# Dense query transposes with quadrant copies into a pre-zeroed block-diagonal query buffer

A Trainium2 kernel in raw Bass, reviewed for correctness before it was run.

## The reference

~~~python
import numpy as np
import jax
import jax.numpy as jnp
def _softmax(x, axis=-1):
    return jax.nn.softmax(x, axis=axis)
def _gelu(x):
    return jax.nn.gelu(x, approximate=True)
def _silu(x):
    return jax.nn.silu(x)
def _sigmoid(x):
    return jax.nn.sigmoid(x)
def _layernorm(x, axis=-1, eps=1e-05):
    m = jnp.mean(x, axis=axis, keepdims=True)
    v = jnp.var(x, axis=axis, keepdims=True)
    return (x - m) / jnp.sqrt(v + eps)
def _scatter_add(tgt, idx, src, axis=0):
    return tgt.at[idx].add(src)
def _segment_sum(src, seg, n):
    return jax.ops.segment_sum(src, seg, n)
kernel_name = 'mk_xattn_ffn_d1_seqx_r8_50bb1d'
def setup_inputs(seed: int=0):
    np.random.seed(seed)
    _w = jnp.asarray
    def _rec_inputs():
        import jax
        import jax.numpy as jnp
        _rk = jax.random.key(seed)
        x = -0.000125 + 0.9999 * jax.random.normal(jax.random.fold_in(_rk, 1), (64, 64, 256), jnp.float32)
        _lenS = 64 - jax.random.randint(jax.random.fold_in(_rk, 7), (64,), 0, max(1, 64 // 4) + 1, jnp.int32)
        _lenS2 = 64 - jax.random.randint(jax.random.fold_in(_rk, 8), (64,), 0, max(1, 64 // 4) + 1, jnp.int32)
        _ctx_2048P = jax.random.normal(jax.random.fold_in(_rk, 11), (64, 16, 256), jnp.float32)
        _ctx_2048c = jax.random.dirichlet(jax.random.fold_in(_rk, 511), 0.3 * jnp.ones((16,), jnp.float32), (64, 64))
        _ctx_2048t = jnp.einsum('bsk,bkd->bsd', _ctx_2048c, _ctx_2048P)
        _ctx_2048t = _ctx_2048t * jax.lax.rsqrt(jnp.mean(jnp.square(_ctx_2048t)) + 1e-12) * 0.953939
        ctx_2048 = 1.72703e-05 + 1.00003 * (_ctx_2048t + 0.3 * jax.random.normal(jax.random.fold_in(_rk, 611), (64, 64, 256), jnp.float32))
        return (x, ctx_2048)
    x, ctx_2048 = _rec_inputs()
    def _L0_xattn_setup():
        import jax, jax.numpy as jnp
        import numpy as np
        DIM = 256
        NH = 16
        HD = DIM // NH
        EPS = 1e-06
        IMG_LEN = 257
        def rms_norm(x, w, eps=EPS):
            xf = x.astype(jnp.float32)
            y = xf * jax.lax.rsqrt(jnp.mean(xf * xf, axis=-1, keepdims=True) + eps)
            return y.astype(x.dtype) * w
        def linear(x, w, b):
            return jnp.einsum('blc,oc->blo', x, w) + b
        def attention(q, k, v):
            scale = 1.0 / jnp.sqrt(jnp.asarray(HD, q.dtype))
            scores = jnp.einsum('bqhd,bkhd->bhqk', q, k) * scale
            probs = jax.nn.softmax(scores, axis=-1)
            return jnp.einsum('bhqk,bkhd->bqhd', probs, v)
        key = jax.random.key(seed)
        ks = jax.random.split(key, 12)
        B, L = (2, 1024)
        s = 0.02
        inp = {'x': jax.random.normal(ks[0], (B, L, DIM), jnp.float32), 'context': jax.random.normal(ks[1], (B, 769, DIM), jnp.float32), 'q_w': jax.random.normal(ks[2], (DIM, DIM), jnp.float32) * s, 'q_b': jnp.zeros((DIM,), jnp.float32), 'k_w': jax.random.normal(ks[3], (DIM, DIM), jnp.float32) * s, 'k_b': jnp.zeros((DIM,), jnp.float32), 'v_w': jax.random.normal(ks[4], (DIM, DIM), jnp.float32) * s, 'v_b': jnp.zeros((DIM,), jnp.float32), 'k_img_w': jax.random.normal(ks[5], (DIM, DIM), jnp.float32) * s, 'k_img_b': jnp.zeros((DIM,), jnp.float32), 'v_img_w': jax.random.normal(ks[6], (DIM, DIM), jnp.float32) * s, 'v_img_b': jnp.zeros((DIM,), jnp.float32), 'o_w': jax.random.normal(ks[7], (DIM, DIM), jnp.float32) * s, 'o_b': jnp.zeros((DIM,), jnp.float32), 'norm_q_w': jnp.ones((DIM,), jnp.float32), 'norm_k_w': jnp.ones((DIM,), jnp.float32), 'norm_k_img_w': jnp.ones((DIM,), jnp.float32)}
        return inp
    _L0_xattn_all = _L0_xattn_setup()
    _L0_xattn_in = {k: v for k, v in _L0_xattn_all.items() if k in ('q_w', 'q_b', 'k_w', 'k_b', 'v_w', 'v_b', 'k_img_w', 'k_img_b', 'v_img_w', 'v_img_b', 'o_w', 'o_b', 'norm_q_w', 'norm_k_w', 'norm_k_img_w')}
    del _L0_xattn_all
    def _L0_ffn_setup():
        import jax, jax.numpy as jnp
        import numpy as np
        TOP_K = 2
        key = jax.random.key(seed)
        k1, k2, k3, k4 = jax.random.split(key, 4)
        B, S, H, I, E = (2, 128, 256, 176, 8)
        hidden_states = jax.random.normal(k1, (B, S, H), dtype=jnp.float32)
        gate_w = jax.random.normal(k2, (E, H), dtype=jnp.float32) * (1.0 / np.sqrt(H))
        w1 = jax.random.normal(k3, (E, 2 * I, H), dtype=jnp.float32) * (1.0 / np.sqrt(H))
        w2 = jax.random.normal(k4, (E, H, I), dtype=jnp.float32) * (1.0 / np.sqrt(I))
        return {'hidden_states': hidden_states, 'gate_w': gate_w, 'w1': w1, 'w2': w2}
    _L0_ffn_all = _L0_ffn_setup()
    _L0_ffn_in = {k: v for k, v in _L0_ffn_all.items() if k in ('gate_w', 'w1', 'w2')}
    del _L0_ffn_all
    return {'x': x, 'ctx_2048': ctx_2048, 'L0_xattn_q_w': _L0_xattn_in['q_w'], 'L0_xattn_q_b': _L0_xattn_in['q_b'], 'L0_xattn_k_w': _L0_xattn_in['k_w'], 'L0_xattn_k_b': _L0_xattn_in['k_b'], 'L0_xattn_v_w': _L0_xattn_in['v_w'], 'L0_xattn_v_b': _L0_xattn_in['v_b'], 'L0_xattn_k_img_w': _L0_xattn_in['k_img_w'], 'L0_xattn_k_img_b': _L0_xattn_in['k_img_b'], 'L0_xattn_v_img_w': _L0_xattn_in['v_img_w'], 'L0_xattn_v_img_b': _L0_xattn_in['v_img_b'], 'L0_xattn_o_w': _L0_xattn_in['o_w'], 'L0_xattn_o_b': _L0_xattn_in['o_b'], 'L0_xattn_norm_q_w': _L0_xattn_in['norm_q_w'], 'L0_xattn_norm_k_w': _L0_xattn_in['norm_k_w'], 'L0_xattn_norm_k_img_w': _L0_xattn_in['norm_k_img_w'], 'L0_ffn_gate_w': _L0_ffn_in['gate_w'], 'L0_ffn_w1': _L0_ffn_in['w1'], 'L0_ffn_w2': _L0_ffn_in['w2']}
def reference(x, ctx_2048, L0_xattn_q_w, L0_xattn_q_b, L0_xattn_k_w, L0_xattn_k_b, L0_xattn_v_w, L0_xattn_v_b, L0_xattn_k_img_w, L0_xattn_k_img_b, L0_xattn_v_img_w, L0_xattn_v_img_b, L0_xattn_o_w, L0_xattn_o_b, L0_xattn_norm_q_w, L0_xattn_norm_k_w, L0_xattn_norm_k_img_w, L0_ffn_gate_w, L0_ffn_w1, L0_ffn_w2):
    import jax
    import jax.numpy as jnp
    def _L0_xattn_ref(x, context, q_w, q_b, k_w, k_b, v_w, v_b, k_img_w, k_img_b, v_img_w, v_img_b, o_w, o_b, norm_q_w, norm_k_w, norm_k_img_w):
        import jax, jax.numpy as jnp
        import numpy as np
        DIM = 256
        NH = 16
        HD = DIM // NH
        EPS = 1e-06
        IMG_LEN = 257
        def rms_norm(x, w, eps=EPS):
            xf = x.astype(jnp.float32)
            y = xf * jax.lax.rsqrt(jnp.mean(xf * xf, axis=-1, keepdims=True) + eps)
            return y.astype(x.dtype) * w
        def linear(x, w, b):
            return jnp.einsum('blc,oc->blo', x, w) + b
        def attention(q, k, v):
            scale = 1.0 / jnp.sqrt(jnp.asarray(HD, q.dtype))
            scores = jnp.einsum('bqhd,bkhd->bhqk', q, k) * scale
            probs = jax.nn.softmax(scores, axis=-1)
            return jnp.einsum('bhqk,bkhd->bqhd', probs, v)
        B, L, _ = x.shape
        ctx_img = context[:, :IMG_LEN]
        ctx_txt = context[:, IMG_LEN:]
        q = rms_norm(linear(x, q_w, q_b), norm_q_w).reshape(B, L, NH, HD)
        k = rms_norm(linear(ctx_txt, k_w, k_b), norm_k_w).reshape(B, -1, NH, HD)
        v = linear(ctx_txt, v_w, v_b).reshape(B, -1, NH, HD)
        k_img = rms_norm(linear(ctx_img, k_img_w, k_img_b), norm_k_img_w).reshape(B, -1, NH, HD)
        v_img = linear(ctx_img, v_img_w, v_img_b).reshape(B, -1, NH, HD)
        img_x = attention(q, k_img, v_img)
        txt_x = attention(q, k, v)
        out = (txt_x + img_x).reshape(B, L, DIM)
        return linear(out, o_w, o_b)
    def _L0_ffn_ref(hidden_states, gate_w, w1, w2):
        import jax, jax.numpy as jnp
        import numpy as np
        TOP_K = 2
        B, S, H = hidden_states.shape
        E = gate_w.shape[0]
        T = B * S
        x = hidden_states.reshape(T, H)
        logits = jnp.einsum('th,eh->te', x, gate_w)
        probs = jax.nn.softmax(logits, axis=-1)
        topw, sel = jax.lax.top_k(probs, TOP_K)
        topw = topw / jnp.sum(topw, axis=-1, keepdims=True)
        combine = jnp.zeros((T, E), dtype=x.dtype).at[jnp.arange(T)[:, None], sel].add(topw)
        gate_up = jnp.einsum('th,eoh->eto', x, w1)
        g, u = jnp.split(gate_up, 2, axis=-1)
        act = jax.nn.silu(g) * u
        expert_out = jnp.einsum('eti,ehi->eth', act, w2)
        out = jnp.einsum('eth,te->th', expert_out, combine)
        return out.reshape(B, S, H)
    x = x + _L0_xattn_ref(_layernorm(x, axis=-1), ctx_2048, L0_xattn_q_w, L0_xattn_q_b, L0_xattn_k_w, L0_xattn_k_b, L0_xattn_v_w, L0_xattn_v_b, L0_xattn_k_img_w, L0_xattn_k_img_b, L0_xattn_v_img_w, L0_xattn_v_img_b, L0_xattn_o_w, L0_xattn_o_b, L0_xattn_norm_q_w, L0_xattn_norm_k_w, L0_xattn_norm_k_img_w)
    x = x + _L0_ffn_ref(_layernorm(x, axis=-1), L0_ffn_gate_w, L0_ffn_w1, L0_ffn_w2)
    return x
_drawn_inputs = setup_inputs
def setup_inputs(seed=0):
    import zlib
    import numpy as np
    out = dict(_drawn_inputs(seed))
    spreads = {'L0_xattn_q_b': (0.0, 0.289),
     'L0_xattn_k_b': (0.0, 0.1),
     'L0_xattn_v_b': (0.0, 0.1),
     'L0_xattn_k_img_b': (0.0, 0.797),
     'L0_xattn_v_img_b': (0.0, 0.1),
     'L0_xattn_o_b': (0.0, 0.1),
     'L0_xattn_norm_q_w': (1.0, 0.6),
     'L0_xattn_norm_k_w': (1.0, 0.2),
     'L0_xattn_norm_k_img_w': (1.0, 0.6)}
    factors = {}
    for name, (base, spread) in spreads.items():
        noise = np.random.default_rng([zlib.crc32(name.encode()), seed]).standard_normal(out[name].shape)
        drawn = base * np.exp(spread * noise) if base else spread * noise
        out[name] = jnp.asarray(drawn.astype(out[name].dtype))
    for name, factor in factors.items():
        out[name] = (out[name] * factor).astype(out[name].dtype)
    return out
~~~

## The kernel before

This version passed the check below.

Parts that the change does not touch are left out, as marked.

~~~python
from contextlib import ExitStack
import numpy as np
import concourse.bass as bass
from concourse import mybir
ALU = mybir.AluOpType
ACT = mybir.ActivationFunctionType
AX = mybir.AxisListType
F32 = mybir.dt.float32
F32R = mybir.dt.float32r
F16 = mybir.dt.float16
BF16 = mybir.dt.bfloat16
I32 = mybir.dt.int32
U32 = mybir.dt.uint32
P = 128
B, L, D = 64, 64, 256
NH, HD = 16, 16
NE, FI = 8, 176
KC = D // P
NB = P // L
T = B * L
NT = T // P
NPAIR = NH // 2
NQ = NPAIR // KC
QC = P + 2 * HD
QN = NPAIR * QC
KX = D + HD
VW = HD + 1
IMG_LEN = 257
assert L <= IMG_LEN
REG = T + P
ROWS = NE * REG + P
ROW = D + 2
NSLOT = 72
RING = 8
assert NSLOT * P >= 2 * T + NE * (P - 1) - P + 1 and NSLOT % RING == 0
EW = 2 * KC * FI + 2 * D
FA, FB = P, FI - P
WS = NE * EW // NT
assert WS * NT == NE * EW
SKEW = 4
LAST = NT + 7
class Tile:
    def __init__(self, j, s):
# ... lines 44 to 49 left out
        self.twins = j * 2 + s // 2
def need(eng, sem, value):
    if isinstance(value, int) and value <= 0:
        return
    eng.wait_ge(sem, value)
def need_alone(eng, passed, sem, value):
    need(eng, sem, value)
    if not isinstance(value, int):
        eng.sem_inc(passed, 1)
def build(nc, x, ctx_t, w_proj, w_exp, w_gate, bias, norm_q, norm_k, out):
    sorted_rows = nc.dram_tensor("sorted_rows", (ROWS, ROW), F32, kind="Internal").ap()
    expert_out = nc.dram_tensor("expert_out", (2 * T, D), F32, kind="Internal").ap()
# ... lines 62 to 64 left out
def build_in(nc, stack, x, ctx_t, w_proj, w_exp, w_gate, bias, norm_q, norm_k, out,
             sorted_rows, expert_out):
    def sb(name, shape, dt):
        return stack.enter_context(nc.sbuf_tensor(name, shape, dt))
    def sem(name):
        return stack.enter_context(nc.semaphore(name))
    bank = stack.enter_context(nc.psum_tensor("bank", [P, 8, 512], F32))
# ... lines 72 to 104 left out
    square = sb("square", [P, 2, D], BF16)
    sumsq = sb("sumsq", [P, 2, 2], F32)
    ms_eps = sb("ms_eps", [P, 2, 2], F32)
    r_qk = sb("r_qk", [P, 2, 2], F32)
    v_sb = sb("v_sb", [P, 2, 2, NPAIR, VW], F32)
    v_bd = sb("v_bd", [P, 2, NB, 2, NPAIR * VW], F32)
    qp_h = sb("qp_h", [P, 2, NB, KC, NQ, L], F16)
    qp_l = sb("qp_l", [P, 2, NB, KC, NQ, L], F16)
    late = sb("late", [P, 4096], F32)
    qn = late[:, 0:QN]
    kn = late[:, QN:QN + 2 * 2 * KX].rearrange("p (b x) -> p b x", b=2)
    kp = late[:, QN + 4 * KX:QN + 4 * KX + 4 * 2 * P].bitcast(F16).rearrange(
        "p (u n b c q l) -> p u n b c q l", u=2, n=2, b=NB, c=KC, q=2)
    row_max = sb("row_max", [P, 2, NH], F32)
    neg_max = sb("neg_max", [P, 2, 2 * NH], BF16)
    neg_max_t = sb("neg_max_t", [2 * NH, 2, P], BF16)
    probs = sb("probs", [P, 2, NB * NPAIR * L], F32)
    wp_f = probs[:, :, :].rearrange("p a b -> p (a b)")
    r_sum = sb("r_sum", [P, 2, NH], F32)
    att = sb("att", [P, 2, NH, HD], F32)
    at_h = sb("at_h", [P, 2, KC, P], F32R)
# ... lines 126 to 167 left out
    cum_of = cum_of.rearrange("p (e f) -> p e f", e=NE)
    cum = cum.rearrange("p (a e) -> p a e", a=2)
    tiles_i, count_i, pad_at = tiles_i.bitcast(I32), count_i.bitcast(I32), pad_at.bitcast(I32)
    fin_in = [we[:, n * 4 * D:(n + 1) * 4 * D].bitcast(F32).rearrange("p (k m d) -> p k m d", k=2, m=2)
              for we in (we_h, we_l) for n in range(NT // 4)]
    def flat(t):
        return t.rearrange("p q l -> p (q l)")
    def k_parts(t, part):
        return kp[:, t.par, part].rearrange("p b c q l -> p (c q) b l")
    def q_part(dst, t, c):
        return dst[:, t.par, :, c, :, :].rearrange("p b g l -> p g b l")
    x_first, x_second, x_third, x_rest = sem("x_first"), sem("x_second"), sem("x_third"), sem("x_rest")
    w_loaded = [sem("w_qk_loaded"), sem("w_vo_loaded")]
    bias_loaded, norms_loaded, gate_w_loaded = sem("bias_loaded"), sem("norms_loaded"), sem("gate_w_loaded")
    ctx_loaded = [sem(f"ctx_loaded{p}") for p in range(2)]
    we_loaded = [sem(f"we_loaded{p}") for p in range(2)]
    v_spread = [sem(f"v_spread{p}") for p in range(2)]
    row_sent = [sem(f"row_sent{s}") for s in range(SKEW)]
    pads_sent = sem("pads_sent")
    sp_passed, pool_passed, dve_passed, pe_passed = (sem(n) for n in ("sp_passed", "pool_passed", "dve_passed", "pe_passed"))
    pool_setup = sem("pool_setup")
    dve_setup = sem("dve_setup")
    w_hi_ready, bias_parts_ready = sem("w_hi_ready"), sem("bias_parts_ready")
    names = """ln1_stats ln1_mean ln1_veps ln1_rstd ln1_shift xn_ready x_transposed xt_h_ready xt_l_ready
        ct_h_ready ct_ready k_projected projected v_ready q_squared k_squared qk_veps qk_rstd qn_ready kn_ready
        k_transposed k_h_ready k_l_ready q0_transposed q0_h_ready q0_l_ready q1_transposed
        q1_h_ready q1_l_ready max_scored max_found neg_hi_ready neg_max_ready
        neg_max_transposed neg_max_t_ready scored probs_ready weighed sum_inverted att_ready
        att_transposed at_h_ready at_l_ready o_projected x1_ready ln2_stats ln2_mean ln2_veps
        ln2_rstd row_ready row2_ready h_transposed ht_ready gated logit_ready we_h_ready we_ready ids_set""".split()
    S = {n: sem(n) for n in names}
    pair_names = "tops no_ready gap_ready choice_ready e_gap_ready routed counts_ready place_ready filled_new place_sel place_sum place_set weight_set1 weight_set2 weight_set3".split()
    R = {n: sem(n) for n in pair_names}
    plan = sem("plan")
    hs_loaded = [sem(f"hs_loaded{r}") for r in range(RING)]
    y_sent = [sem(f"y_sent{r}") for r in range(4)]
    names2 = """h2_transposed h2_h_ready h2_l_ready gate_up silu_ready act_ready act_transposed
        au_h_ready au_l_ready y_done y_ready""".split()
    F = {n: sem(n) for n in names2}
# ... lines 207 to 217 left out
    SETUP_POOL = 21
    SETUP_DVE = 10
    SETUP_DVE_QK = 8
    WQK = 2 * KC * D
    def send_pads(eng, first):
        eng.wait_ge(plan, 1)
        for e in range(first, NE, 2):
            at = eng.value_load(pad_at[0:1, e:e + 1], min_val=0, max_val=NE * REG)
            eng.dma_start(sorted_rows[bass.ds(at, P), :], pad_rows[:, :]).then_inc(pads_sent, 16)
    @block.sync
    def _(sp):
# ... lines 229 to 293 left out
    def _(pool):
# ... lines 295 to 372 left out
        def weights(a, b, pp):
            need_alone(pool, pool_passed, R["e_gap_ready"], a.pair + 1)
            need_alone(pool, pool_passed, S["row2_ready"], b.n + 1)
            w = row[:, :, a.slot:a.slot + 2, D + 1:D + 2].rearrange("p k m d -> p k (m d)")
            pool.tensor_scalar(one_e[:, :], e_gap[:, pp, :], 1.0, 1.0, ALU.mult, ALU.add).then_inc(R["weight_set1"], 1)
            need_alone(pool, pool_passed, R["weight_set1"], a.pair + 1)
            pool.tensor_tensor(w[:, 0, :], one_e[:, :], one_neg[:, :], ALU.pow).then_inc(R["weight_set2"], 1)
            need_alone(pool, pool_passed, R["weight_set2"], a.pair + 1)
            pool.tensor_tensor(w[:, 1, :], e_gap[:, pp, :], w[:, 0, :], ALU.mult).then_inc(R["weight_set3"], 1)
        def send(t):
            need_alone(pool, pool_passed, S["row2_ready"], t.n + 1)
# ... lines 384 to 402 left out
            if Tile(j, s - 7).live:
                send(Tile(j, s - 7))
            if Tile(j, s - 3).live:
                ln2(Tile(j, s - 3))
            if Tile(j, s).live:
                split_weights(Tile(j, s))
        ln1(Tile(0, 0))
        split_ctx(Tile(0, 0))
        ln1(Tile(0, 1))
        turns_sp(pool, turn)
        def send_y(j, r):
            need_alone(pool, pool_passed, F["y_ready"], j * RING + r + 1)
            pool.indirect_dma_start(
                expert_out, bass.IndirectOffsetOnAxis(ap=hs[:, r, D:D + 1].bitcast(U32), axis=0),
                y_sb[:, r % 4, :], None, bounds_check=2 * T - 1, oob_is_err=False
            ).then_inc(y_sent[r % 4], 16)
        with pool.Fori(0, NSLOT // RING) as j:
            for r in range(RING):
                send_y(j, r)
    @block.scalar
    def _(act):
# ... lines 424 to 429 left out
            act.wait_ge(S["ln1_shift"], t.n + 1)
            need(act, S["x_transposed"], t.n - 1)
            act.activation(xn[:, t.par, :], x1[:, t.at, :], ACT.Identity, bias=shift[:, t.par, :],
                           scale=rstd[:, t.par, :]).then_inc(S["xn_ready"], 1)
        def k_hi(t):
            act.wait_ge(S["k_transposed"], t.n + 1)
            need(act, S["scored"], t.n - 1)
            act.copy(k_parts(t, 0), kq_bank.rearrange("p (x b l) -> p x b l", b=NB, l=L)
                     ).then_inc(S["k_h_ready"], 1)
        def q_hi(t, c, src):
            act.wait_ge(S[f"q{c}_transposed"], t.n + 1)
            need(act, S["scored"], t.n - 1)
            act.copy(q_part(qp_h, t, c), src.rearrange("p (g b l) -> p g b l", g=NQ, b=NB)
                     ).then_inc(S[f"q{c}_h_ready"], 1)
        def row_copy(t):
            act.wait_ge(S["row_ready"], t.n + 1)
            if t.quads_ok:
                act.wait_ge(row_sent[t.slot], t.quad * 32)
            act.copy(row[:, 1, t.slot, 0:D], row[:, 0, t.slot, 0:D]).then_inc(S["row2_ready"], 1)
        def neg_max_rows(t):
            act.wait_ge(S["neg_max_transposed"], t.n + 1)
            need(act, S["scored"], t.n - 1)
            act.copy(neg_max_t[:, t.par, :], mo_bank[0:2 * NH, 0:P // 2].bitcast(BF16)
# ... lines 453 to 485 left out
        def k_scale(t):
# ... lines 487 to 490 left out
            act.activation(dst, k_bank[:, 0:D].rearrange("p (g q d) -> p q g d", g=NPAIR, q=2), ACT.Copy,
                           scale=r_qk[:, t.par, 1:2]).then_inc(S["kn_ready"], 1)
        def logits_copy(t):
            act.wait_ge(S["gated"], t.n + 1)
            if t.choice is not None:
                act.wait_ge(R["no_ready"], t.choice)
            act.copy(logit[:, t.par, :], av_bank[:, 0:NE]).then_inc(S["logit_ready"], 1)
        def counts_copy(pair, used):
            act.wait_ge(R["routed"], pair + 1)
            if used:
                act.wait_ge(R["filled_new"], pair)
                act.wait_ge(R["place_ready"], pair)
            act.copy(counts[:, :], kq_bank[:, 0:3 * NE]).then_inc(R["counts_ready"], 1)
        def gap_exp(pair, pp):
            act.wait_ge(R["gap_ready"], pair + 1)
            act.activation(e_gap[:, pp, :], gap[:, pp, :], ACT.Exp).then_inc(R["e_gap_ready"], 1)
        def turn(j, s):
# ... lines 508 to 514 left out
            if s % 2 == 1 and tile(7).live:
                gap_exp(tile(7).pair, (s - 7) // 2 % 2)
            if tile(0).live:
                xt_hi(tile(0))
            if tile(1).live:
                k_hi(tile(1))
            if tile(-1).live:
                ln1_norm(tile(-1))
            if tile(1).live:
                q_hi(tile(1), 0, kq_bank)
            if tile(0).live:
                squares(tile(0))
            if tile(2).live:
                neg_max_rows(tile(2))
            if tile(1).live:
                q_hi(tile(1), 1, tr_bank)
            if tile(3).live:
                att_hi(tile(3))
            if tile(0).live:
                v_copy(tile(0))
            if tile(4).live:
                row_copy(tile(4))
            if tile(0).live:
                k_scale(tile(0))
            if s % 2 == 0 and tile(6).live:
# ... lines 540 to 554 left out
        act.wait_ge(bias_loaded, 16)
        act.copy(bias_hl[:, :].rearrange("r (m d) -> r m d", m=4), bias_f).then_inc(bias_parts_ready, 1)
        act.wait_ge(pool_setup, SETUP_POOL)
        act.activation(bias_f, bias_f, ACT.Copy, scale=zero_one[:, 1:2]).then_inc(bias_parts_ready, 1)
# ... lines 559 to 573 left out
        def au_hi(m, p):
            act.wait_ge(F["act_transposed"], m + 1)
            need(act, F["y_done"], m - 1)
            act.copy(au_h[:, p, 0, :], bank[:, 4 + p, 0:P]).then_inc(F["au_h_ready"], 1)
            act.copy(au_h[0:FB, p, 1, :], bank[0:FB, 4 + p, P:2 * P]).then_inc(F["au_h_ready"], 1)
        def y_copy(m, r, reuse, q):
            act.wait_ge(F["y_done"], m + 1)
            if reuse is not None:
                act.wait_ge(y_sent[r], reuse)
            act.copy(y_sb[:, r, :], bank[:, 6 + q, 0:D]).then_inc(F["y_ready"], 1)
        def turn2(j, r, static):
            i = j * RING + r
# ... lines 586 to 601 left out
    def _(dve):
        done = [0]
        def setup(ins):
            done[0] += 1
            ins.then_inc(dve_setup, 1)
        def after():
            dve.wait_ge(dve_setup, done[0])
        bias_h4 = bias_hl[:, :].rearrange("r (m d) -> r m d", m=4)
        setup(dve.memset(ones_row_f[:, :], 1.0))
        setup(dve.memset(v_sb[:, :, :, :, :], 1.0))
        setup(dve.memset(v_bd[:, :, :, :, :], 0.0))
        setup(dve.memset(late[:, 0:QN + 4 * KX], 0.0))
        after()
        setup(dve.tensor_copy(ones_row[:, :], ones_row_f[:, :]))
        def split_lo(n):
            dve.wait_ge(w_hi_ready, n + 1)
            setup(dve.tensor_tensor(wp_l[:, 2 * n:2 * n + 2, :, :].rearrange("p m c n -> p (m c n)"),
                                    wp_f[:, n * WQK:(n + 1) * WQK],
                                    wp_h[:, 2 * n:2 * n + 2, :, :].rearrange("p m c n -> p (m c n)").bitcast(F32),
                                    ALU.subtract))
        def split_biases():
# ... lines 623 to 630 left out
        def ln1_stats(t, loaded):
            if loaded is not None:
                dve.wait_ge(loaded, 32 if loaded is x_rest else 16)
            dve.bn_stats(stats[:, t.par, :], x1[:, t.at, :]).then_inc(S["ln1_stats"], 1)
        def ln1_mean(t):
            need(dve, S["xn_ready"], t.n - 1)
            need_alone(dve, dve_passed, S["ln1_stats"], t.n + 1)
            dve.bn_aggr(mean_var[:, t.par, :], stats[:, t.par, :]).then_inc(S["ln1_mean"], 1)
        def xt_lo(t):
            dve.wait_ge(S["xt_h_ready"], t.n + 1)
            need(dve, S["projected"], t.n - 1)
            dve.tensor_tensor(xt_l[:, t.par, :, :], tr_bank[:, 0:D].rearrange("p (c n) -> p c n", c=KC),
                              xt_h[:, t.par, :, :].bitcast(F32), ALU.subtract).then_inc(S["xt_l_ready"], 1)
        def k_lo(t):
            dve.wait_ge(S["k_h_ready"], t.n + 1)
            need(dve, S["scored"], t.n - 1)
            dve.tensor_tensor(k_parts(t, 1), kq_bank.rearrange("p (x b l) -> p x b l", b=NB, l=L), k_parts(t, 0), ALU.subtract).then_inc(S["k_l_ready"], 1)
        def q_lo(t, c, src):
            dve.wait_ge(S[f"q{c}_h_ready"], t.n + 1)
            need(dve, S["scored"], t.n - 1)
            dve.tensor_tensor(q_part(qp_l, t, c), src.rearrange("p (g b l) -> p g b l", g=NQ, b=NB), q_part(qp_h, t, c), ALU.subtract).then_inc(S[f"q{c}_l_ready"], 1)
        def find_max(t):
            dve.wait_ge(S["max_scored"], t.n + 1)
            dve.tensor_reduce(row_max[:, t.par, :], score_bank.rearrange("p (h k) -> p h k", h=NH),
                              AX.X, ALU.max).then_inc(S["max_found"], 1)
        def neg_max_hi(t):
            dve.wait_ge(S["max_found"], t.n + 1)
            need(dve, S["neg_max_transposed"], t.n - 1)
            dve.tensor_scalar(neg_max[:, t.par, 0:NH], row_max[:, t.par, :], -1.0, None, ALU.mult
                              ).then_inc(S["neg_hi_ready"], 1)
        def neg_max_lo(t):
            dve.wait_ge(S["neg_hi_ready"], t.n + 1)
            dve.scalar_tensor_tensor(neg_max[:, t.par, NH:2 * NH], row_max[:, t.par, :], -1.0,
                                     neg_max[:, t.par, 0:NH], ALU.mult, ALU.subtract
                                     ).then_inc(S["neg_max_ready"], 1)
        def invert_sums(t):
            dve.wait_ge(S["weighed"], t.n + 1)
            v = av_bank[:, 0:NH * VW].rearrange("p (h d) -> p h d", h=NH)
            dve.reciprocal(r_sum[:, t.par, :], v[:, :, HD:VW].rearrange("p h d -> p (h d)")).then_inc(S["sum_inverted"], 1)
        def normalise(t):
            v = av_bank[:, 0:NH * VW].rearrange("p (h d) -> p h d", h=NH)
# ... lines 672 to 675 left out
                              ).then_inc(S["att_ready"], 1)
        def att_lo(t):
            dve.wait_ge(S["at_h_ready"], t.n + 1)
            need(dve, S["o_projected"], t.n - 1)
            dve.tensor_tensor(at_l[:, t.par, :, :], av_bank[:, 0:D].rearrange("p (c n) -> p c n", c=KC),
                              at_h[:, t.par, :, :].bitcast(F32), ALU.subtract).then_inc(S["at_l_ready"], 1)
        def q_scale(t):
            dve.wait_ge(S["qk_rstd"], t.n + 1)
            dve.wait_ge(S["v_ready"], t.n + 1)
            need(dve, S["q1_transposed"], t.n)
            dst = qn.rearrange("p (g x) -> p g x", x=QC)[:, :, 0:2 * HD]
            src, norm = (a.rearrange("p (g y) -> p g y", g=NPAIR) for a in (qv_bank[:, 0:D], qk_norm[:, :]))
            dve.scalar_tensor_tensor(dst, src, r_qk[:, t.par, 0:1], norm, ALU.mult, ALU.mult).then_inc(S["qn_ready"], 1)
        def residual(t):
            dve.wait_ge(S["o_projected"], t.n + 1)
            dve.tensor_tensor(x1[:, t.at, :], mo_bank[:, 0:D], x1[:, t.at, :], ALU.add).then_inc(S["x1_ready"], 1)
            need_alone(dve, dve_passed, S["x1_ready"], t.n + 1)
            dve.bn_stats(stats2[:, t.par, :], x1[:, t.at, :]).then_inc(S["ln2_stats"], 1)
            need(dve, S["row_ready"], t.n - 1)
            need_alone(dve, dve_passed, S["ln2_stats"], t.n + 1)
            dve.bn_aggr(mean_var2[:, t.par, :], stats2[:, t.par, :]).then_inc(S["ln2_mean"], 1)
        def ln2_norm(t):
# ... lines 698 to 700 left out
            dve.tensor_scalar(row[:, 0, t.slot, 0:D], x1[:, t.at, :], mean_var2[:, t.par, 0:1], rstd2[:, t.par, :],
                              ALU.subtract, ALU.mult).then_inc(S["row_ready"], 1)
        def choose(a, b, pp):
            need_alone(dve, dve_passed, S["logit_ready"], b.n + 1)
# ... lines 705 to 707 left out
            for m in range(2):
                dve.max_index(top8_no[:, m, :], top8[:, m, :], logit[:, m, :]).then_inc(R["no_ready"], 1)
            dve.tensor_tensor(gap[:, pp, :], top8[:, :, 1], top8[:, :, 0], ALU.subtract).then_inc(R["gap_ready"], 1)
            dve.wait_ge(R["no_ready"], a.pair * 3 + 2)
            dve.tensor_copy(top_no[:, :, :], top8_no[:, :, 0:2]).then_inc(R["no_ready"], 1)
            dve.wait_ge(R["no_ready"], a.pair * 3 + 3)
            for k in range(2):
                dve.tensor_tensor(chosen[:, pp, k, :, :], expert_no[:, :].unsqueeze(1).to_broadcast([P, 2, NE]),
                                  top_no[:, :, k:k + 1].to_broadcast([P, 2, NE]), ALU.is_equal
                                  ).then_inc(R["choice_ready"], 1)
            dve.wait_ge(R["choice_ready"], a.pair * 3 + 2)
            dve.tensor_tensor(chosen_b[:, pp, :, :], chosen[:, pp, 0, :, :], chosen[:, pp, 1, :, :], ALU.add
                              ).then_inc(R["choice_ready"], 1)
        def route(a, b, pp):
            dve.wait_ge(R["counts_ready"], a.pair + 1)
            dve.tensor_tensor(place[:, :, :], counts[:, 0:2 * NE].rearrange("p (m e) -> p m e", m=2),
                              filled[:, :].unsqueeze(1).to_broadcast([P, 2, NE]), ALU.add
# ... lines 725 to 728 left out
            dve.tensor_tensor(place_of[:, :, :, :], chosen[:, pp, :, :, :],
                              place[:, :, :].unsqueeze(1).to_broadcast([P, 2, 2, NE]), ALU.mult
                              ).then_inc(R["place_sel"], 1)
            dve.wait_ge(R["place_sel"], a.pair + 1)
            dve.tensor_reduce(place_f[:, :, :], place_of[:, :, :, :], AX.X, ALU.add).then_inc(R["place_sum"], 1)
            dve.wait_ge(R["place_sum"], a.pair + 1)
            if a.sent is not None:
                dve.wait_ge(row_sent[a.slot], a.sent)
                dve.wait_ge(row_sent[b.slot], a.sent)
            dve.tensor_copy(place_i[:, pp, :, :], place_f[:, :, :]).then_inc(R["place_set"], 1)
        def turn(j, s):
# ... lines 740 to 759 left out
            if tile(3).live:
                invert_sums(tile(3))
            if tile(2).live:
                neg_max_lo(tile(2))
            if tile(3).live:
                normalise(tile(3))
            if ahead:
                ln1_mean(ahead)
            if tile(1).live:
                q_lo(tile(1), 0, kq_bank)
            if tile(4).live:
                ln2_norm(tile(4))
            if s % 2 == 0 and tile(6).live:
                choose(tile(6), tile(5), (s - 6) // 2 % 2)
            if s % 2 == 1 and tile(7).live:
                route(tile(7), tile(6), (s - 7) // 2 % 2)
            if tile(1).live:
                q_lo(tile(1), 1, tr_bank)
            if tile(3).live:
                att_lo(tile(3))
            if tile(0).live:
                q_scale(tile(0))
            if tile(3).live:
                residual(tile(3))
        for n in range(2):
            t = Tile(0, n)
            t.at = n
# ... lines 787 to 795 left out
        steps = [0]
        def step(ins):
            steps[0] += 1
            ins.then_inc(plan, 1)
        def stepped():
            dve.wait_ge(plan, steps[0])
# ... lines 802 to 835 left out
        def gate_mult(m, p, r):
            dve.wait_ge(F["silu_ready"], m + 1)
            need(dve, F["act_transposed"], m - 1)
            dve.scalar_tensor_tensor(act_u[:, p, :], silu_g[:, p, :], hs[:, r, D + 1:D + 2], bank[:, 2 + p, FI:2 * FI],
                                     ALU.mult, ALU.mult).then_inc(F["act_ready"], 1)
        def au_lo(m, p):
            dve.wait_ge(F["au_h_ready"], m * 2 + 2)
            need(dve, F["y_done"], m - 1)
            dve.tensor_tensor(au_l[:, p, 0, :], bank[:, 4 + p, 0:P], au_h[:, p, 0, :].bitcast(F32),
                              ALU.subtract).then_inc(F["au_l_ready"], 1)
            dve.tensor_tensor(au_l[0:FB, p, 1, :], bank[0:FB, 4 + p, P:2 * P], au_h[0:FB, p, 1, :].bitcast(F32),
                              ALU.subtract).then_inc(F["au_l_ready"], 1)
        def turn2(j, r, static):
            i = j * RING + r
# ... lines 850 to 863 left out
    def _(pe):
        pe.wait_ge(pool_setup, SETUP_POOL)
        QM, KM, VM, OM = range(4)
        def three(dst, a_h, a_l, b_h, b_l, start, stop):
            pe.matmul(dst, a_h, b_h, start=start, stop=False)
            pe.matmul(dst, a_h, b_l, start=False, stop=False)
            return pe.matmul(dst, a_l, b_h, start=False, stop=stop)
        def project(dst, a_h, a_l, m):
            for c in range(KC):
                three(dst, a_h[:, c, :], a_l[:, c, :], wp_h[:, m, c, :], wp_l[:, m, c, :], c == 0, False)
            return pe.matmul(dst, ones_row[:, :], bias_hl[:, m * D:(m + 1) * D], start=False, stop=True)
        def tr_x(t):
            pe.wait_ge(S["xn_ready"], t.n + 1)
            need(pe, S["q1_l_ready"], t.n - 1)
            need(pe, S["ht_ready"], t.n - 4)
            for c in range(KC):
                ins = pe.transpose(tr_bank[:, c * P:(c + 1) * P], xn[:, t.par, c * P:(c + 1) * P], ident[:, :])
            ins.then_inc(S["x_transposed"], 1)
        def tr_k(t):
            pe.wait_ge(S["kn_ready"], t.n + 1)
            need(pe, S["q0_l_ready"], t.n)
            if t.counted is not None:
                pe.wait_ge(R["counts_ready"], t.counted)
            for c in range(KC):
                for q in range(2):
                    at = (c * 2 + q) * P
                    ins = pe.transpose(kq_bank[:, at:at + P], kn[:, t.par, q * D + c * P:q * D + (c + 1) * P], ident[:, :])
            ins.then_inc(S["k_transposed"], 1)
        def tr_q(t, c, dst):
            for g in range(NQ):
                at = c * NQ * QC + g * P
                ins = pe.transpose(dst[:, g * P:(g + 1) * P], qn[:, at:at + P], ident[:, :])
            ins.then_inc(S[f"q{c}_transposed"], 1)
        def tr_q0(t):
            pe.wait_ge(S["qn_ready"], t.n + 1)
            pe.wait_ge(S["k_l_ready"], t.n + 1)
            tr_q(t, 0, kq_bank)
        def tr_q1(t, x_read):
            pe.wait_ge(S["xt_l_ready"], x_read)
            tr_q(t, 1, tr_bank)
        def score_max(t):
            pe.wait_ge(S["k_h_ready"], t.n + 1)
            pe.wait_ge(S["q0_h_ready"], t.n + 1)
            pe.wait_ge(S["q1_h_ready"], t.n + 1)
            need(pe, S["probs_ready"], t.n)
            for b in range(NB):
                for c in range(KC):
                    for gh in range(NQ // 2):
                        at = ((b * KC + c) * NQ // 2 + gh) * P
                        ins = pe.matmul(score_bank[:, at:at + P], flat(qp_h[:, t.par, b, c, 2 * gh:2 * gh + 2, :]),
                                        flat(kp[:, t.par, 0, b, c, :, :]), start=True, stop=True)
            ins.then_inc(S["max_scored"], 1)
        def weigh(t):
            pe.wait_ge(S["probs_ready"], t.n + 1)
# ... lines 918 to 920 left out
            for b in range(NB):
                for g in range(NPAIR):
                    at = (b * NPAIR + g) * L
                    ins = pe.matmul(av_bank[b * L:(b + 1) * L, g * 2 * VW:(g + 1) * 2 * VW],
                                    probs[:, t.par, at:at + L],
                                    v_bd[:, t.par, b, :, g * VW:(g + 1) * VW], start=True, stop=True)
            ins.then_inc(S["weighed"], 1)
        def project_qkv(t):
            pe.wait_ge(S["xt_h_ready"], t.n + 1)
            pe.wait_ge(S["xt_l_ready"], t.n + 1)
            pe.wait_ge(S["ct_ready"], t.n + 1)
            need(pe, S["qn_ready"], t.n)
# ... lines 933 to 937 left out
            if t.first:
                pe.wait_ge(dve_setup, SETUP_DVE)
            project(qv_bank[:, D:2 * D], ct_h[:, t.par], ct_l[:, t.par], VM).then_inc(S["projected"], 1)
        def tr_max(t):
            pe.wait_ge(S["neg_max_ready"], t.n + 1)
            need(pe, S["x1_ready"], t.n - 1)
            pe.transpose(mo_bank[0:2 * NH, 0:P // 2].bitcast(BF16), neg_max[:, t.par, :], ident_b[:, :]
                         ).then_inc(S["neg_max_transposed"], 1)
        def tr_att(t):
            pe.wait_ge(S["att_ready"], t.n + 1)
            for c in range(KC):
                ins = pe.transpose(av_bank[:, c * P:(c + 1) * P],
                                   att[:, t.par, c * 8:(c + 1) * 8, :].rearrange("p h d -> p (h d)"), ident[:, :])
            ins.then_inc(S["att_transposed"], 1)
        def tr_h(t):
            pe.wait_ge(S["row_ready"], t.n + 1)
            pe.wait_ge(S["xt_l_ready"], t.xt_read)
            pe.wait_ge(S["q1_l_ready"], t.q_read)
            for c in range(KC):
                ins = pe.transpose(tr_bank[:, c * P:(c + 1) * P], row[:, 0, t.slot, c * P:(c + 1) * P], ident[:, :])
            ins.then_inc(S["h_transposed"], 1)
        def score(t):
            pe.wait_ge(S["neg_max_t_ready"], t.n + 1)
            pe.wait_ge(S["k_l_ready"], t.n + 1)
            pe.wait_ge(S["q0_l_ready"], t.n + 1)
            pe.wait_ge(S["q1_l_ready"], t.n + 1)
            pe.wait_ge(S["max_found"], t.n + 1)
            for b in range(NB):
                for c in range(KC):
                    dst = score_bank[:, (b * KC + c) * NQ * L:(b * KC + c + 1) * NQ * L]
                    k_h, k_l = (flat(kp[:, t.par, n, b, c, :, :]) for n in range(2))
                    q_h, q_l = (flat(q[:, t.par, b, c, :, :]) for q in (qp_h, qp_l))
                    pe.matmul(dst, k_h, q_h, start=True, stop=False)
                    pe.matmul(dst, k_h, q_l, start=False, stop=False)
                    pe.matmul(dst, k_l, q_h, start=False, stop=False)
                    for gh in range(NQ // 2):
                        ins = pe.matmul(dst[:, gh * P:(gh + 1) * P], head_of[:, (b * KC + c) * NQ // 2 + gh, :],
                                        neg_max_t[:, t.par, :], start=False, stop=gh == NQ // 2 - 1)
            ins.then_inc(S["scored"], 1)
        def gate(t):
            pe.wait_ge(S["ht_ready"], t.n + 1)
# ... lines 979 to 983 left out
            for half in range(2):
                rows = slice(half * 64, half * 64 + 64)
                for c in range(KC):
                    ins = pe.matmul(av_bank[rows, 0:NE], ht[:, t.par, c, rows], gate_w[:, c, :],
                                    start=(c == 0), stop=(c == KC - 1))
            ins.then_inc(S["gated"], 1)
        def project_out(t):
            pe.wait_ge(S["at_h_ready"], t.n + 1)
            pe.wait_ge(S["at_l_ready"], t.n + 1)
            if t.max_read is not None:
                pe.wait_ge(S["neg_max_t_ready"], t.max_read)
            project(mo_bank[:, 0:D], at_h[:, t.par], at_l[:, t.par], OM).then_inc(S["o_projected"], 1)
        def count_rows(pair, pp, q_read):
            pe.wait_ge(R["choice_ready"], pair * 3 + 3)
            pe.wait_ge(S["q0_l_ready"], q_read)
            a, b = chosen_b[:, pp, 0, :], chosen_b[:, pp, 1, :]
            c = kq_bank
            pe.matmul(c[:, 0:NE], below[:, :], a, start=True, stop=True)
            pe.matmul(c[:, NE:2 * NE], below[:, :], b, start=True, stop=False)
            pe.matmul(c[:, NE:2 * NE], ones_b[:, :], a, start=False, stop=True)
            pe.matmul(c[:, 2 * NE:3 * NE], ones_b[:, :], a, start=True, stop=False)
            pe.matmul(c[:, 2 * NE:3 * NE], ones_b[:, :], b, start=False, stop=True).then_inc(R["routed"], 1)
        def turn(j, s):
            static = isinstance(j, int)
            i = j * SKEW + s
            def tile(lag):
                return Tile(j, s - lag)
            def seen(value):
                return min(value, NT) if static else value
            if tile(0).live:
                tr_x(tile(0))
            if tile(1).live:
                t = tile(1)
                t.counted = j * 2 + (s - 7) // 2 + 1 if s % 2 == 1 and (not static or i >= 7) else None
                tr_k(t)
            if tile(2).live:
                score_max(tile(2))
            if tile(3).live:
                weigh(tile(3))
            if tile(1).live:
                tr_q0(tile(1))
            if tile(0).live:
                t = tile(0)
                t.first = static and i == 0
                project_qkv(t)
            if tile(2).live:
                tr_max(tile(2))
            if tile(1).live:
                tr_q1(tile(1), seen(i + 1))
            if tile(3).live:
                tr_att(tile(3))
            if tile(2).live:
                score(tile(2))
            if s % 2 == 0 and tile(6).live:
                count_rows(tile(6).pair, (s - 6) // 2 % 2, seen(i))
            if tile(4).live:
                t = tile(4)
                t.xt_read, t.q_read = seen(i + 1), seen(i)
                tr_h(t)
            if tile(3).live:
                t = tile(3)
                t.max_read = seen(i - 1)
                project_out(t)
            if tile(4).live:
                t = tile(4)
                t.att_read = seen(i - 2)
                t.first = static and i == 4
                gate(t)
        turns_sp(pe, turn)
        def tr_hs(m, p, j, r):
            pe.wait_ge(hs_loaded[r], (j + 1) * 16)
            for c in range(KC):
                ins = pe.transpose(bank[:, p, c * P:(c + 1) * P], hs[:, r, c * P:(c + 1) * P], ident[:, :])
            ins.then_inc(F["h2_transposed"], 1)
        def weights_of(m):
            return pe.value_load(slot_w[0:1, bass.ds(m, 1)], min_val=0, max_val=(NE - 1) * EW)
        def gate_up(m, p, w):
            pe.wait_ge(F["h2_l_ready"], m + 1)
            for c in range(KC):
                w_h, w_l = (t[:, c * 2 * FI:][:, bass.ds(w, 2 * FI)] for t in (we_h, we_l))
                ins = three(bank[:, 2 + p, 0:2 * FI], hst_h[:, p, c, :], hst_l[:, p, c, :], w_h, w_l, c == 0, c == KC - 1)
            ins.then_inc(F["gate_up"], 1)
        def tr_act(m, p):
            pe.wait_ge(F["act_ready"], m + 1)
            pe.transpose(bank[:, 4 + p, 0:P], act_u[:, p, 0:FA], ident[:, :])
            pe.transpose(bank[0:FB, 4 + p, P:2 * P], act_u[:, p, FA:FI], ident[:, :]).then_inc(F["act_transposed"], 1)
        def down(m, p, w):
            pe.wait_ge(F["au_l_ready"], m * 2 + 2)
            need(pe, F["y_ready"], m - 1)
            for n, rows in enumerate((FA, FB)):
                w_h, w_l = (t[0:rows, 2 * KC * FI + n * D:][:, bass.ds(w, D)] for t in (we_h, we_l))
                ins = three(bank[:, 6 + p, 0:D], au_h[0:rows, p, n, :], au_l[0:rows, p, n, :], w_h, w_l, n == 0, n == 1)
            ins.then_inc(F["y_done"], 1)
        pe.wait_ge(plan, PLAN)
        pe.wait_ge(S["we_ready"], NT)
# ... lines 1079 to 1095 left out
PLAN = 14
# ... lines 1097 to 1114 left out
def kernel(**inputs):
# ... lines 1116 to 1145 left out
    args = [nc.dram_tensor(n, a.shape, mybir.dt.from_np(a.dtype), kind="ExternalInput").ap()
            for n, a in arrays.items()]
    out = nc.dram_tensor("out", (T, D), F32, kind="ExternalOutput").ap()
# ... lines 1149 to 1152 left out
~~~

## The change

The query path used to write `qn` with padded columns, so that eight window transposes produced the block-diagonal queries, zeros included, across two PSUM banks. The new version keeps `qn` dense at 256 columns and transposes it with two instructions into `kq_bank` alone. It then copies each 32-partition group into its own `g` slot of `qp_h` and `qp_l`, whose other slots GpSimd zeroes once before the tile loop. This removes six transposes per tile, takes queries out of `tr_bank`, and merges the `q0`/`q1` semaphores into one set, in which `q_h_ready` and `q_l_ready` count `NQ` per tile.

~~~diff
--- before.py
+++ after.py
@@ -20,10 +20,8 @@
 T = B * L
 NT = T // P
 NPAIR = NH // 2
 NQ = NPAIR // KC
-QC = P + 2 * HD
-QN = NPAIR * QC
 KX = D + HD
 VW = HD + 1
 IMG_LEN = 257
 assert L <= IMG_LEN
@@ -110,11 +108,11 @@
     v_bd = sb("v_bd", [P, 2, NB, 2, NPAIR * VW], F32)
     qp_h = sb("qp_h", [P, 2, NB, KC, NQ, L], F16)
     qp_l = sb("qp_l", [P, 2, NB, KC, NQ, L], F16)
     late = sb("late", [P, 4096], F32)
-    qn = late[:, 0:QN]
-    kn = late[:, QN:QN + 2 * 2 * KX].rearrange("p (b x) -> p b x", b=2)
-    kp = late[:, QN + 4 * KX:QN + 4 * KX + 4 * 2 * P].bitcast(F16).rearrange(
+    qn = late[:, 0:D]
+    kn = late[:, D:D + 2 * 2 * KX].rearrange("p (b x) -> p b x", b=2)
+    kp = late[:, D + 4 * KX:D + 4 * KX + 4 * 2 * P].bitcast(F16).rearrange(
         "p (u n b c q l) -> p u n b c q l", u=2, n=2, b=NB, c=KC, q=2)
     row_max = sb("row_max", [P, 2, NH], F32)
     neg_max = sb("neg_max", [P, 2, 2 * NH], BF16)
     neg_max_t = sb("neg_max_t", [2 * NH, 2, P], BF16)
@@ -173,10 +171,12 @@
     def flat(t):
         return t.rearrange("p q l -> p (q l)")
     def k_parts(t, part):
         return kp[:, t.par, part].rearrange("p b c q l -> p (c q) b l")
-    def q_part(dst, t, c):
-        return dst[:, t.par, :, c, :, :].rearrange("p b g l -> p g b l")
+    def q_part(dst, t, g):
+        return dst[g * 2 * HD:(g + 1) * 2 * HD, t.par, :, :, g, :].rearrange("p b c l -> p c b l")
+    def q_bank(g):
+        return kq_bank[g * 2 * HD:(g + 1) * 2 * HD, 0:D].rearrange("p (c b l) -> p c b l", c=KC, b=NB)
     x_first, x_second, x_third, x_rest = sem("x_first"), sem("x_second"), sem("x_third"), sem("x_rest")
     w_loaded = [sem("w_qk_loaded"), sem("w_vo_loaded")]
     bias_loaded, norms_loaded, gate_w_loaded = sem("bias_loaded"), sem("norms_loaded"), sem("gate_w_loaded")
     ctx_loaded = [sem(f"ctx_loaded{p}") for p in range(2)]
@@ -186,13 +186,13 @@
     pads_sent = sem("pads_sent")
     sp_passed, pool_passed, dve_passed, pe_passed = (sem(n) for n in ("sp_passed", "pool_passed", "dve_passed", "pe_passed"))
     pool_setup = sem("pool_setup")
     dve_setup = sem("dve_setup")
+    q_cleared = sem("q_cleared")
     w_hi_ready, bias_parts_ready = sem("w_hi_ready"), sem("bias_parts_ready")
     names = """ln1_stats ln1_mean ln1_veps ln1_rstd ln1_shift xn_ready x_transposed xt_h_ready xt_l_ready
         ct_h_ready ct_ready k_projected projected v_ready q_squared k_squared qk_veps qk_rstd qn_ready kn_ready
-        k_transposed k_h_ready k_l_ready q0_transposed q0_h_ready q0_l_ready q1_transposed
-        q1_h_ready q1_l_ready max_scored max_found neg_hi_ready neg_max_ready
+        k_transposed k_h_ready k_l_ready q_transposed q_h_ready q_l_ready max_scored max_found neg_hi_ready neg_max_ready
         neg_max_transposed neg_max_t_ready scored probs_ready weighed sum_inverted att_ready
         att_transposed at_h_ready at_l_ready o_projected x1_ready ln2_stats ln2_mean ln2_veps
         ln2_rstd row_ready row2_ready h_transposed ht_ready gated logit_ready we_h_ready we_ready ids_set""".split()
     S = {n: sem(n) for n in names}
@@ -408,8 +408,11 @@
                 split_weights(Tile(j, s))
         ln1(Tile(0, 0))
         split_ctx(Tile(0, 0))
         ln1(Tile(0, 1))
+        for q in (qp_h, qp_l):
+            pool.memset(q[:, :, :, :, :, :].rearrange("p u b c g l -> p (u b c g l)").bitcast(F32), 0.0
+                        ).then_inc(q_cleared, 1)
         turns_sp(pool, turn)
         def send_y(j, r):
             need_alone(pool, pool_passed, F["y_ready"], j * RING + r + 1)
             pool.indirect_dma_start(
@@ -435,13 +438,16 @@
             act.wait_ge(S["k_transposed"], t.n + 1)
             need(act, S["scored"], t.n - 1)
             act.copy(k_parts(t, 0), kq_bank.rearrange("p (x b l) -> p x b l", b=NB, l=L)
                      ).then_inc(S["k_h_ready"], 1)
-        def q_hi(t, c, src):
-            act.wait_ge(S[f"q{c}_transposed"], t.n + 1)
+        def q_hi(t):
+            act.wait_ge(S["q_transposed"], t.n + 1)
+            if t.n_static == 0:
+                act.wait_ge(q_cleared, 2)
             need(act, S["scored"], t.n - 1)
-            act.copy(q_part(qp_h, t, c), src.rearrange("p (g b l) -> p g b l", g=NQ, b=NB)
-                     ).then_inc(S[f"q{c}_h_ready"], 1)
+            for g in range(NQ):
+                ins = act.copy(q_part(qp_h, t, g), q_bank(g))
+                ins.then_inc(S["q_h_ready"], 1)
         def row_copy(t):
             act.wait_ge(S["row_ready"], t.n + 1)
             if t.quads_ok:
                 act.wait_ge(row_sent[t.slot], t.quad * 32)
@@ -520,15 +526,15 @@
                 k_hi(tile(1))
             if tile(-1).live:
                 ln1_norm(tile(-1))
             if tile(1).live:
-                q_hi(tile(1), 0, kq_bank)
+                t = tile(1)
+                t.n_static = t.n if isinstance(j, int) else None
+                q_hi(t)
             if tile(0).live:
                 squares(tile(0))
             if tile(2).live:
                 neg_max_rows(tile(2))
-            if tile(1).live:
-                q_hi(tile(1), 1, tr_bank)
             if tile(3).live:
                 att_hi(tile(3))
             if tile(0).live:
                 v_copy(tile(0))
@@ -609,9 +615,9 @@
         bias_h4 = bias_hl[:, :].rearrange("r (m d) -> r m d", m=4)
         setup(dve.memset(ones_row_f[:, :], 1.0))
         setup(dve.memset(v_sb[:, :, :, :, :], 1.0))
         setup(dve.memset(v_bd[:, :, :, :, :], 0.0))
-        setup(dve.memset(late[:, 0:QN + 4 * KX], 0.0))
+        setup(dve.memset(late[:, D:D + 4 * KX], 0.0))
         after()
         setup(dve.tensor_copy(ones_row[:, :], ones_row_f[:, :]))
         def split_lo(n):
             dve.wait_ge(w_hi_ready, n + 1)
@@ -644,12 +650,14 @@
         def k_lo(t):
             dve.wait_ge(S["k_h_ready"], t.n + 1)
             need(dve, S["scored"], t.n - 1)
             dve.tensor_tensor(k_parts(t, 1), kq_bank.rearrange("p (x b l) -> p x b l", b=NB, l=L), k_parts(t, 0), ALU.subtract).then_inc(S["k_l_ready"], 1)
-        def q_lo(t, c, src):
-            dve.wait_ge(S[f"q{c}_h_ready"], t.n + 1)
+        def q_lo(t):
+            dve.wait_ge(S["q_h_ready"], NQ * t.n + NQ)
             need(dve, S["scored"], t.n - 1)
-            dve.tensor_tensor(q_part(qp_l, t, c), src.rearrange("p (g b l) -> p g b l", g=NQ, b=NB), q_part(qp_h, t, c), ALU.subtract).then_inc(S[f"q{c}_l_ready"], 1)
+            for g in range(NQ):
+                dve.tensor_tensor(q_part(qp_l, t, g), q_bank(g), q_part(qp_h, t, g), ALU.subtract
+                                  ).then_inc(S["q_l_ready"], 1)
         def find_max(t):
             dve.wait_ge(S["max_scored"], t.n + 1)
             dve.tensor_reduce(row_max[:, t.par, :], score_bank.rearrange("p (h k) -> p h k", h=NH),
                               AX.X, ALU.max).then_inc(S["max_found"], 1)
@@ -681,12 +689,10 @@
                               at_h[:, t.par, :, :].bitcast(F32), ALU.subtract).then_inc(S["at_l_ready"], 1)
         def q_scale(t):
             dve.wait_ge(S["qk_rstd"], t.n + 1)
             dve.wait_ge(S["v_ready"], t.n + 1)
-            need(dve, S["q1_transposed"], t.n)
-            dst = qn.rearrange("p (g x) -> p g x", x=QC)[:, :, 0:2 * HD]
-            src, norm = (a.rearrange("p (g y) -> p g y", g=NPAIR) for a in (qv_bank[:, 0:D], qk_norm[:, :]))
-            dve.scalar_tensor_tensor(dst, src, r_qk[:, t.par, 0:1], norm, ALU.mult, ALU.mult).then_inc(S["qn_ready"], 1)
+            need(dve, S["q_transposed"], t.n)
+            dve.scalar_tensor_tensor(qn, qv_bank[:, 0:D], r_qk[:, t.par, 0:1], qk_norm[:, :], ALU.mult, ALU.mult).then_inc(S["qn_ready"], 1)
         def residual(t):
             dve.wait_ge(S["o_projected"], t.n + 1)
             dve.tensor_tensor(x1[:, t.at, :], mo_bank[:, 0:D], x1[:, t.at, :], ALU.add).then_inc(S["x1_ready"], 1)
             need_alone(dve, dve_passed, S["x1_ready"], t.n + 1)
@@ -765,17 +771,15 @@
                 normalise(tile(3))
             if ahead:
                 ln1_mean(ahead)
             if tile(1).live:
-                q_lo(tile(1), 0, kq_bank)
+                q_lo(tile(1))
             if tile(4).live:
                 ln2_norm(tile(4))
             if s % 2 == 0 and tile(6).live:
                 choose(tile(6), tile(5), (s - 6) // 2 % 2)
             if s % 2 == 1 and tile(7).live:
                 route(tile(7), tile(6), (s - 7) // 2 % 2)
-            if tile(1).live:
-                q_lo(tile(1), 1, tr_bank)
             if tile(3).live:
                 att_lo(tile(3))
             if tile(0).live:
                 q_scale(tile(0))
@@ -873,39 +877,32 @@
                 three(dst, a_h[:, c, :], a_l[:, c, :], wp_h[:, m, c, :], wp_l[:, m, c, :], c == 0, False)
             return pe.matmul(dst, ones_row[:, :], bias_hl[:, m * D:(m + 1) * D], start=False, stop=True)
         def tr_x(t):
             pe.wait_ge(S["xn_ready"], t.n + 1)
-            need(pe, S["q1_l_ready"], t.n - 1)
+            need(pe, S["xt_l_ready"], t.n)
             need(pe, S["ht_ready"], t.n - 4)
             for c in range(KC):
                 ins = pe.transpose(tr_bank[:, c * P:(c + 1) * P], xn[:, t.par, c * P:(c + 1) * P], ident[:, :])
             ins.then_inc(S["x_transposed"], 1)
         def tr_k(t):
             pe.wait_ge(S["kn_ready"], t.n + 1)
-            need(pe, S["q0_l_ready"], t.n)
+            need(pe, S["q_l_ready"], NQ * t.n)
             if t.counted is not None:
                 pe.wait_ge(R["counts_ready"], t.counted)
             for c in range(KC):
                 for q in range(2):
                     at = (c * 2 + q) * P
                     ins = pe.transpose(kq_bank[:, at:at + P], kn[:, t.par, q * D + c * P:q * D + (c + 1) * P], ident[:, :])
             ins.then_inc(S["k_transposed"], 1)
-        def tr_q(t, c, dst):
-            for g in range(NQ):
-                at = c * NQ * QC + g * P
-                ins = pe.transpose(dst[:, g * P:(g + 1) * P], qn[:, at:at + P], ident[:, :])
-            ins.then_inc(S[f"q{c}_transposed"], 1)
-        def tr_q0(t):
+        def tr_q(t):
             pe.wait_ge(S["qn_ready"], t.n + 1)
             pe.wait_ge(S["k_l_ready"], t.n + 1)
-            tr_q(t, 0, kq_bank)
-        def tr_q1(t, x_read):
-            pe.wait_ge(S["xt_l_ready"], x_read)
-            tr_q(t, 1, tr_bank)
+            for c in range(KC):
+                ins = pe.transpose(kq_bank[:, c * P:(c + 1) * P], qn[:, c * P:(c + 1) * P], ident[:, :])
+            ins.then_inc(S["q_transposed"], 1)
         def score_max(t):
             pe.wait_ge(S["k_h_ready"], t.n + 1)
-            pe.wait_ge(S["q0_h_ready"], t.n + 1)
-            pe.wait_ge(S["q1_h_ready"], t.n + 1)
+            pe.wait_ge(S["q_h_ready"], NQ * t.n + NQ)
             need(pe, S["probs_ready"], t.n)
             for b in range(NB):
                 for c in range(KC):
                     for gh in range(NQ // 2):
@@ -951,17 +948,15 @@
             ins.then_inc(S["att_transposed"], 1)
         def tr_h(t):
             pe.wait_ge(S["row_ready"], t.n + 1)
             pe.wait_ge(S["xt_l_ready"], t.xt_read)
-            pe.wait_ge(S["q1_l_ready"], t.q_read)
             for c in range(KC):
                 ins = pe.transpose(tr_bank[:, c * P:(c + 1) * P], row[:, 0, t.slot, c * P:(c + 1) * P], ident[:, :])
             ins.then_inc(S["h_transposed"], 1)
         def score(t):
             pe.wait_ge(S["neg_max_t_ready"], t.n + 1)
             pe.wait_ge(S["k_l_ready"], t.n + 1)
-            pe.wait_ge(S["q0_l_ready"], t.n + 1)
-            pe.wait_ge(S["q1_l_ready"], t.n + 1)
+            pe.wait_ge(S["q_l_ready"], NQ * t.n + NQ)
             pe.wait_ge(S["max_found"], t.n + 1)
             for b in range(NB):
                 for c in range(KC):
                     dst = score_bank[:, (b * KC + c) * NQ * L:(b * KC + c + 1) * NQ * L]
@@ -994,9 +989,9 @@
                 pe.wait_ge(S["neg_max_t_ready"], t.max_read)
             project(mo_bank[:, 0:D], at_h[:, t.par], at_l[:, t.par], OM).then_inc(S["o_projected"], 1)
         def count_rows(pair, pp, q_read):
             pe.wait_ge(R["choice_ready"], pair * 3 + 3)
-            pe.wait_ge(S["q0_l_ready"], q_read)
+            pe.wait_ge(S["q_l_ready"], q_read)
             a, b = chosen_b[:, pp, 0, :], chosen_b[:, pp, 1, :]
             c = kq_bank
             pe.matmul(c[:, 0:NE], below[:, :], a, start=True, stop=True)
             pe.matmul(c[:, NE:2 * NE], below[:, :], b, start=True, stop=False)
@@ -1020,26 +1015,24 @@
                 score_max(tile(2))
             if tile(3).live:
                 weigh(tile(3))
             if tile(1).live:
-                tr_q0(tile(1))
+                tr_q(tile(1))
             if tile(0).live:
                 t = tile(0)
                 t.first = static and i == 0
                 project_qkv(t)
             if tile(2).live:
                 tr_max(tile(2))
-            if tile(1).live:
-                tr_q1(tile(1), seen(i + 1))
             if tile(3).live:
                 tr_att(tile(3))
             if tile(2).live:
                 score(tile(2))
             if s % 2 == 0 and tile(6).live:
-                count_rows(tile(6).pair, (s - 6) // 2 % 2, seen(i))
+                count_rows(tile(6).pair, (s - 6) // 2 % 2, NQ * seen(i))
             if tile(4).live:
                 t = tile(4)
-                t.xt_read, t.q_read = seen(i + 1), seen(i)
+                t.xt_read = seen(i + 1)
                 tr_h(t)
             if tile(3).live:
                 t = tile(3)
                 t.max_read = seen(i - 1)
~~~

## The check

The check is the build for the chip, then a run in the instruction-level simulator with its race detector on. The run must end, and the outputs must be finite and agree with the reference within bounds. The ways it can end:

A. it passes
B. a data race: two accesses to the same memory (SBUF, PSUM or DRAM) that nothing orders, a PSUM bank conflict among them
C. a semaphore race: a wait that different increments can meet, or an increment or clear that is not ordered with a wait and can change what the wait sees
D. deadlock or hang: instructions wait on each other for ever, whether the build finds the cycle, the simulator stops, or the run times out
E. NaN or inf turns up in an output or on the way
F. wrong values: finite, but they differ from the reference by more than the check allows
G. a read of memory that was never written or still holds another tile's data, or an access out of bounds
H. the build refuses the kernel: no space, an operand or instruction that the hardware rules do not allow, or a check of the builder such as low-precision accumulation
I. the chip stops the program with an error

## The review, before the run

**Zero background (least trusted).** Every matmul over `qp_h` and `qp_l` reads all 128 partitions, so 96 of them in each `g` slot must be zero.
- The two `pool.memset` calls cover 2·2·2·4·64 = 2048 fp16, or 1024 fp32 words, per partition. Each increments `q_cleared`.
- ScalarE runs `act.wait_ge(q_cleared, 2)` before its first copy, for tile 0. That tile falls in the static prologue, where `t.n` is an int.
- VectorE's first write to `qp_l` follows `q_h_ready`, so it inherits the order through ScalarE. TensorE does too, through `q_h_ready` and `q_l_ready`.
- Later tiles write only the diagonal slots, so the zeros survive in both `par` halves.

**Layout.** Pair (c, g) used to start at column c·640+g·160, and its window at c·640+g·128. Its rows therefore landed at partitions 32g to 32g+31. The dense transpose puts dimension c·128+32g+k at partition 32g+k of chunk c, which is the same place. `q_bank(g)` reads columns as (c b l), and `q_part` reorders `p b c l` to `p c b l`, so the shapes agree at [32, 2, 2, 64]. Input and output both start at partition 32g, and each subtract takes one PSUM and one SBUF input.

**Counts.** `ins.then_inc(S["q_h_ready"], 1)` is inside the loop, so there are four per tile; `q_l_ready` also gets four.
- `q_lo`, `score_max` and `score` wait for `NQ * t.n + NQ`.
- `tr_k` waits for `NQ * t.n`, meaning the previous tile was read.
- `count_rows` waits for `NQ * seen(i)`; at turn i, tiles 0 to i-1 give exactly 4i, capped at 128 in the epilogue.
- `q_transposed` counts one per tile, and `tr_q` increments on its last transpose only.
- Each counter has a single incrementing engine, so every threshold is unambiguous.

**kq_bank.** `tr_k` overwrites it after the previous `q_lo`, and after `counts_ready` where routing used it. `tr_q` waits for `k_l_ready`, so both k reads are finished. ScalarE reads all four groups before VectorE starts. Columns 256 to 511 keep old k data that nobody reads.

**tr_bank.** Only x and h use it now. `tr_x` waits for `xt_l_ready >= t.n` and `ht_ready >= t.n - 4`. `tr_h` waits for `xt_l_ready` of the tile transposed in the same turn. In the epilogue, `gate` waits for `ht_ready` before the next `tr_h`.

**qp reuse.** Both writers wait for `scored >= t.n - 1`, so tile n-2's last reader is done.

**qn.** It is single-buffered. `q_scale` waits for `q_transposed >= t.n` and writes all 256 columns, so dropping its zero fill is safe.

**late.** `qn` occupies 0–255, `kn` 256–1343 and `kp` 1344–2367. The memset still covers all of `kn`, and the setup count is unchanged. Second-phase tenants start after the last routing count, which follows every query and key read on TensorE.

**Deadlock.** `tr_q` sits where `tr_q0` was, with the same two waits. `q_hi` and `q_lo` keep the earlier of their two positions. `k_hi`, `k_lo` and `neg_max_lo` still precede them, so no cycle is added. GpSimd's clear precedes its turn loop and waits on no query work.

**Numerics.** The fp16 hi/lo split and the scaling operands are unchanged, and the old padding zeros are replaced by exact zeros.

**Residual build risk.** Unseen code might still name `QN`, `QC` or a `q0`/`q1` semaphore. The fp16-to-fp32 `bitcast` widens, and `NQ * t.n` puts the integer on the left of a loop expression. All three look ordinary, but no visible line proves them. An unseen setup alias of `qp_h` or `qp_l` would race with the clear.

Chances: A 87%, B 3%, C 1%, D 2%, E 1%, F 1%, G 1%, H 4%, I 0%.
Forecast: A.

## The result

The version passed the check.

## Why

The riskiest place is the zero background of `qp_h` and `qp_l`.

- Each `g` slot is written on 32 partitions, but `score_max` and `score` read all 128. In the printed code the other 96 come only from the two `pool.memset` calls, and no printed line later writes them.
- ScalarE's `act.wait_ge(q_cleared, 2)` precedes its first copy, for tile 0. The clear covers both `par` halves, so ScalarE's program order covers tile 1 and later.
- VectorE's first `qp_l` write waits on `q_h_ready`, so it comes after the clear. TensorE's reads wait on `q_h_ready` or `q_l_ready`.
- Without the clear, the score matmuls would read bytes of `qp_h` and `qp_l` that were never written (not run). Without the wait, no printed line would order the GpSimd clear before the ScalarE copy (not run; part of GpSimd's turn is left out).

The layout holds because old and new code place each pair on the same partitions.

- Before, pair g of chunk c began at column c·640+160g in a window that began at c·640+128g, which is offset 32g.
- Now it begins at column c·128+32g of a dense chunk, again offset 32g.
- `q_part` and `q_bank` both start at partition `g * 2 * HD` and both are [32, c, b, l].

The counts of `q_h_ready` and `q_l_ready` moved from one per tile to `NQ` = 4 per tile.

- `ins.then_inc(S["q_h_ready"], 1)` stands inside the loop over g, as does the `q_l_ready` increment. `NQ * t.n + NQ` is therefore met exactly when tile n is complete. One increment per tile would have left that wait unmet for ever (not run).
- `count_rows` gets `NQ * seen(i)`. In turn i, `tr_q` has written tile i-1 into `kq_bank`, and 4i says that VectorE has read it. A bare `seen(i)` would say nothing about tile i-1, since `score` in that turn has already waited for 4(i-1). The order would then rest on `choice_ready`, which VectorE raises in the same turn after `q_lo` (not run).
- The factor must also stay outside the cap. At i = 34 the wait is 4·32 = 128, the total number of increments. An uncapped 4·34 = 136 would never come, and `seen(NQ * i)` would stop at 32, the count of eight tiles (not run).

`kq_bank` now holds k, then q, then counts.

- `tr_q` waits for `k_l_ready` of its own tile, and VectorE gets there only after ScalarE's `k_h_ready`.
- `q_lo` waits for all four ScalarE copies, so the two engines do not read the query columns of one tile at once.
- `tr_k` waits for `NQ * t.n`, and for `counts_ready` where `t.counted` is set.

`tr_bank` lost its query tenant.

- `tr_x` waits for `xt_l_ready` and `ht_ready`.
- Its `xt_l_ready` wait is doubly covered, because `project_qkv` of the previous tile already waited for the same count on TensorE.
- `tr_h` no longer needs a query wait.

`qn` is written in full by `q_scale` after `q_transposed >= t.n`, so it needs no zero fill. The memset of columns 256 to 1343 still covers all of `kn`.

The pass shows that left-out lines do not break the build or race in the simulated run. It does not show which wait carries the order for the other views in the file, nor which of the waits above could be removed, since no run without one is shown.

## On a chip

Nothing shown ran on a chip or measured speed: six transposes are gone, but two ScalarE copies and two VectorE subtracts became four each. The Trainium skill's VectorE page models an instruction that starts in a different quadrant from its predecessor's operands as held until earlier VectorE work finishes, so the four subtracts may not overlap. The same page's hang rule needs an instruction with two SBUF tensor inputs in different quadrants, and by the code each subtract has one PSUM and one SBUF input.

## The review in hindsight

The forecast was right, and two steps decided it. One traced the zero background through every engine: "VectorE's first write to `qp_l` follows `q_h_ready`, so it inherits the order through ScalarE." The other recounted the semaphores in units of four, down to "at turn i, tiles 0 to i-1 give exactly 4i, capped at 128 in the epilogue". That `count_rows` threshold is one easily left unscaled in such a change.

One statement went further than the code printed. "Second-phase tenants start after the last routing count, which follows every query and key read on TensorE" speaks of views of `late` that no visible line defines. The new extents of `qn`, `kn` and `kp`, ending at column 2368 instead of 3392, could be checked; the order of later tenants could not. It belonged in the paragraph on residual risk. The names and expressions listed there as unproved did build.

## What to carry to other kernels

When zeros that each pass used to rewrite become a background cleared once, list every reader of the zeros and find the chain of waits from the clear to each of them, for every buffer half.

When a semaphore goes from one to several increments per tile, rescale every wait on it, including those in other helpers, and keep the factor outside any cap that counts tiles.

When a tenant leaves a shared PSUM bank, look for the waits that had ordered the remaining tenants through it, and find what orders them now.
